# A change to a kernel

A Trainium2 kernel in raw Bass. Each change is traced through the code before it is run; then its result is given, and at the end why.

## The inputs

From the reference program:

~~~python
kernel_name = 'mk_lm_tower_d1_tok_ids256_r4_1c4cf9'
~~~

The reference program's inputs, by name, type and shape:

~~~text
x: int32 [8, 256]
L0_tok_byte_embed: float32 [64, 32]
L0_tok_channel_embed: float32 [4, 32]
L0_tok_start_token: float32 [32]
L0_tok_in_w: float32 [64, 32]
L0_tok_in_b: float32 [64]
L0_tok_conv_w: float32 [6, 64, 64, 3]
L0_tok_conv_b: float32 [6, 64]
L0_tok_pw_w: float32 [6, 64, 64]
L0_tok_pw_b: float32 [6, 64]
L0_tok_out1_w: float32 [64, 64]
L0_tok_out1_b: float32 [64]
L0_tok_out2_w: float32 [64, 64]
L0_tok_out2_b: float32 [64]
L0_attn_Q: float32 [8, 64, 64]
L0_attn_E: float32 [8, 64, 64]
L0_ffn_ln1_w: float32 [64]
L0_ffn_ln2_w: float32 [64]
L0_ffn_wq: float32 [64, 64]
L0_ffn_wk: float32 [32, 64]
L0_ffn_wv: float32 [32, 64]
L0_ffn_wo: float32 [64, 64]
L0_ffn_router_w: float32 [8, 64]
L0_ffn_w1: float32 [8, 170, 64]
L0_ffn_w2: float32 [8, 64, 170]
L0_ffn_w3: float32 [8, 170, 64]
~~~

## The kernel

This version passes the check below. Parts that the changes do not touch are left out, as marked.

~~~python
import concourse.bass as bass
from concourse import mybir
from contextlib import ExitStack
import numpy as np
B, T, C, V, EMB = 8, 256, 64, 64, 32
LAYERS, TAPS, PAD = 6, 3, 64
HEADS = 8
NH, NKV, HD = 4, 2, 16
NE, HID, MAIN = 8, 170, 128
REM = HID - MAIN
PAIRS, TILES, P = 4, 16, 128
RC = 3
# ... lines 13 to 18 left out
ATT_SCALE, FFN_SCALE, HH_SCALE = 64.0, 16.0, 4.0
def tower(nc, x, tcn_w, tcn_b, out2_b, emb, in_b, attn_q, attn_e, qkv_w, wo_t, ln1, ln2, router,
          w1m, w1r, w3m, w3r, w2m, w2r, cos_t, sin_t, out):
    f32, f16, bf16, i32 = mybir.dt.float32, mybir.dt.float16, mybir.dt.bfloat16, mybir.dt.int32
# ... lines 23 to 27 left out
    with ctx:
        def sb(name, shape, dt=f32):
            return ctx.enter_context(nc.sbuf_tensor(name, shape, dt))
        def sem(name):
            return ctx.enter_context(nc.semaphore(name))
        banks = ctx.enter_context(nc.psum_tensor("bank", [P, 8, 512], f32))
        bank = [banks[:, i, :] for i in range(8)]
# ... lines 35 to 57 left out
        ident16 = sb("ident16", [P, P], f16)
        identb = sb("identb", [P, P], bf16)
        trimul = sb("trimul", [P, 64])
# ... lines 61 to 64 left out
        L = sb("L", [P, TILES, V])
        h = sb("h", [P, TILES, V])
        cen = sb("cen", [P, 2, 4, V])
        sqr = sb("sqr", [P, 2, 4, V])
# ... lines 69 to 83 stand in the diff
        hh = shared[:, 0:RING * 512].rearrange("p (j c) -> p j c", j=RING)
        hhx = shared[:, RING * 512:RING * 512 + CH * 512].bitcast(f16) \
            .rearrange("p (j w c) -> p j w c", j=CH, w=2)
        qT = sb("qT", [P, 2, 4, 512])
        oT = sb("oT", [P, 2, 4, P])
        oTx = sb("oTx", [P, 2, 2, 4, P], f16)
        ewx = sb("ewx", [P, 2, 4, C], f16)
# ... lines 91 to 95 left out
        WOH = 2 * C + 2
# ... lines 97 to 102 left out
        rot = sb("rot", [P, 4, 96])
        qst = sb("qst", [P, 2, 4, 6, 6, HD], bf16)
# ... lines 105 to 142 left out
        names = ["ld_tok", "ld_emb", "ld_tcn0", "ld_tcn1", "ld_lns", "ld_attn", "ld_ffn", "ld_w1", "ld_w3", "ld_w2", "stored", "wlow_ready", "high_cast", "lns_ready",
                 "gchain", "consts", "memz", "bd_zero", "vchain", "embc_ready", "table_ps", "table_ready",
# ... lines 145 to 153 stand in the diff
                 "rexp_ready", "gate_ready", "a_ps", "b_ps", "sil_ready", "hh_ready", "w2_ps", "mix_ready",
# ... lines 155 to 161 stand in the diff
        GATE_STEPS = ((3, 4, 6), (14, 15, 16), (25, 26, 27), (30, 31, 34))
        ROUTE_BANK = ((1, 0), (1, 0), (2, 256), (2, 288))
        A_BANK, B_BANK, DOWN_BANK, SUM_BANK, LAST_BANK = (0, 4), (3, 5), (6, 1), 2, (0, 7)
# ... lines 165 to 171 left out
        def _(sp):
# ... lines 173 to 216 left out
            for n_ in range(NH):
                c0 = WOH * (n_ // 2) + C * (n_ % 2)
# ... lines 219 to 226 left out
        def _(pool):
            n = [0]
            def link(ins):
                n[0] += 1
                ins.then_inc(S["gchain"], 1)
                pool.wait_ge(S["gchain"], n[0])
            made = [0]
            def const(ins):
                made[0] += 1
                ins.then_inc(S["consts"], 1)
                pool.wait_ge(S["consts"], made[0])
# ... lines 238 to 266 left out
            link(nc.gpsimd.memset(trimul[:, :], 1.0))
            for half in range(2):
                q = slice(64 * half, 64 * half + 64)
                const(nc.gpsimd.affine_select(out=trimul[q, :], in_=trimul[q, :], compare_op=ALU.is_ge, fill=0.0, base=0,
# ... lines 271 to 279 stand in the diff
                const(nc.gpsimd.affine_select(out=m[:, :, :], in_=m[:, :, :], compare_op=ALU.is_ge, fill=NEG, base=0,
# ... lines 281 to 290 left out
            def split(dst, src, ready):
                link(nc.gpsimd.tensor_copy(dst[:, :, 0, :], src))
                nc.gpsimd.tensor_tensor(dst[:, :, 1, :], src, dst[:, :, 0, :], ALU.subtract).then_inc(S[ready], 1)
            def inverse_root(dst, src, p, before, ready):
                g4 = slice(4 * p, 4 * p + 4)
                pool.wait_ge(S[before], p + 1)
# ... lines 297 to 300 left out
            def first_split(p):
# ... lines 302 to 308 stand in the diff
                nc.gpsimd.tensor_tensor(h[:, g4, :], L[:, g4, :], stat[:, 1, g4].unsqueeze(2)
                                        .to_broadcast([P, 4, V]), ALU.subtract).then_inc(S["h_ready"], 1)
            def variance2_root(p):
                inverse_root(12, 11, p, "var2_ready", "rstd2_ready")
# ... lines 313 to 318 left out
            def square2_root(p):
                inverse_root(6, 5, p, "q1_ready", "rinv_ready")
            def second_split(p):
                pool.wait_ge(S["hr_ready"], p + 1)
                if p:
                    pool.wait_ge(S["trh_ps"], p)
                split(shlB[:, :, :, :], hrB[:, :, :], "hsplit_ready")
            def third_root(p):
                inverse_root(8, 7, p, "ss_ready", "r2_ready")
            def third_split(p):
# ... lines 329 to 335 stand in the diff
                link(nc.gpsimd.tensor_tensor(m[:, :, 0:2, :], m[:, :, 0:2, :], m[:, :, 2:4, :], ALU.add))
# ... lines 337 to 344 left out
            def low_part(u):
# ... lines 346 to 348 left out
                    pool.wait_ge(S["w2_ps"], 16 * (n_ - 1) + 4 * FREED[i] + 4)
# ... lines 350 to 370 stand in the diff
                qk = rq[:, :, 0:96]
# ... lines 372 to 378 left out
                nc.gpsimd.tensor_scalar(vaug[:, TILES - 4:TILES, :, 0:HD],
                                        rq[:, :, 96:128].rearrange("p a (n e) -> p a n e", e=HD), 1.0 / FFN_SCALE,
                                        None, ALU.mult).then_inc(S["v2_ready"], 1)
                pool.wait_ge(S["v2_ready"], 1)
            first_parts = [0]
            def pair_parts(p):
# ... lines 385 to 395 left out
                r6 = rope[:, :, :].rearrange("p a (n e) -> p a n e", e=HD)
                t6 = rot[:, :, :].rearrange("p a (n e) -> p a n e", e=HD)
                d_ = qst[:, p % 2, :, :, :, :]
                q_, k_ = slice(0, 4), slice(4, 6)
# ... lines 400 to 405 left out
            def pair_copies(p):
                d_ = qst[:, p % 2, :, :, :, :]
                q_, k_ = slice(0, 4), slice(4, 6)
# ... lines 409 to 413 left out
            def low_rows(g):
                pool.wait_ge(S["o_high"], g + 1)
                nc.gpsimd.tensor_tensor(oTx[:, g % 2, 1, :, :], oT[:, g % 2, :, :], oTx[:, g % 2, 0, :, :],
                                        ALU.subtract).then_inc(S["o_low"], 1)
                pool.wait_ge(S["o_low"], g + 1)
            for g in range(TILES):
                p, s = g // 4, g % 4
                if g:
# ... lines 422 to 440 stand in the diff
            pair_parts(2)
            second_split(3)
# ... lines 443 to 472 left out
        def _(act):
# ... lines 474 to 533 left out
            def exponentials(p):
                act.wait_ge(S["lsub_ready"], p + 1)
                if p >= 2:
# ... lines 537 to 590 stand in the diff
                    act.wait_ge(S["e_ps"], g - 1)
                nc.scalar.copy(oTx[:, g % 2, 0, :, :], oT[:, g % 2, :, :]).then_inc(S["o_high"], 1)
            def h_rows(p):
                act.wait_ge(S["trh_ps"], p + 1)
                nc.scalar.copy(hTs[:, 4 * p:4 * p + 4, :].rearrange("p a b -> p (a b)"),
                               bank[QKV_BANK[p]][:, 0:256].bitcast(f16)).then_inc(S["hTs_ready"], 1)
            def stacked(g):
# ... lines 598 to 603 stand in the diff
            q_out(0, 2)
            q_out(0, 3)
            outer_out(0)
            exponentials(0)
# ... lines 608 to 636 stand in the diff
                act.wait_ge(S["p2_ps"], 3 * b + u + 1)
# ... lines 638 to 641 left out
            def y_rows(b):
# ... lines 643 to 645 left out
                nc.scalar.copy(yT[:, b % 2, :], bank[7][:, 0:T]).then_inc(S["yT_ready"], 1)
# ... lines 647 to 658 left out
            def second_copies():
                d_ = qst[:, 1, :, :, :, :]
                q_, k_ = slice(0, 4), slice(4, 6)
# ... lines 662 to 718 left out
        def _(dve):
            n = [0]
            def link(ins):
                n[0] += 1
                ins.then_inc(S["vchain"], 1)
                dve.wait_ge(S["vchain"], n[0])
# ... lines 725 to 824 left out
            def ln0_b(p):
                centre(p, L[:, 4 * p:4 * p + 4, :], cen[:, p % 2], sqr[:, p % 2], 3, "var_ready")
# ... lines 827 to 830 left out
            def ln0_c(p):
                g4 = slice(4 * p, 4 * p + 4)
# ... lines 833 to 843 stand in the diff
            def mask_omega(g):
# ... lines 845 to 859 stand in the diff
                if p:
                    dve.wait_ge(S["hr_ready"], p)
                centre(p, h[:, 4 * p:4 * p + 4, :], cenB[:, :, :], sqrB[:, :, :], 11, "var2_ready")
            def last_centre():
                g4 = slice(TILES - 4, TILES)
                h_ = h[:, g4, :]
                dve.wait_ge(S["hr_ready"], 3)
# ... lines 867 to 886 left out
            def ln2_c(p):
                g4 = slice(4 * p, 4 * p + 4)
                dve.wait_ge(S["rstd2_ready"], p + 1)
                link(V_.tensor_tensor(xf[:, g4, :], cenB[:, :, :], bc4(stat[:, 12, g4]), ALU.mult))
                link(V_.tensor_tensor(stat[:, 10, g4], stat[:, 12, g4], stat[:, 12, g4], ALU.mult))
                link(V_.tensor_tensor(stat[:, 10, g4], stat[:, 10, g4], stat[:, 9, g4], ALU.mult))
                V_.tensor_scalar(stat[:, 5, g4], stat[:, 10, g4], 1.0 / V, 1e-6, ALU.mult, ALU.add) \
                    .then_inc(S["q1_ready"], 1)
            def ln2_d(p):
                g4 = slice(4 * p, 4 * p + 4)
                dve.wait_ge(S["rinv_ready"], p + 1)
                if p:
                    dve.wait_ge(S["hsplit_ready"], p)
                V_.tensor_tensor(hrB[:, :, :], xf[:, g4, :], bc4(stat[:, 6, g4]), ALU.mult) \
                    .then_inc(S["hr_ready"], 1)
            def rotary(p):
                dve.wait_ge(S["qkv_ps"], p + 1)
                if p == 2:
                    dve.wait_ge(S["parts1_ready"], 6)
                src = bank[QKV_BANK[p]][:, :].rearrange("p (a c) -> p a c", a=4)
                qk = src[:, :, 0:96]
                for d in range(2):
                    def half(ap, k):
# ... lines 910 to 943 stand in the diff
            last_residual(2)
            last_residual(3)
            logits_out(0)
            dve.wait_ge(S["logits_read"], 1)
            ln0_b(0)
            ln0_a(0)
# ... lines 950 to 957 stand in the diff
            ln0_a(1)
            ln0_b(1)
# ... lines 960 to 972 stand in the diff
                if g == 6:
# ... lines 974 to 1003 stand in the diff
                d_ = nms[:, b % 2, :, 0:3 * NH].rearrange("p a (n k) -> p a n k", k=3)
# ... lines 1005 to 1009 left out
                V_.tensor_tensor(d_[:, :, :, 2], r_, d_[:, :, :, 1], ALU.subtract).then_inc(S["nms_ready"], 1)
# ... lines 1011 to 1016 left out
            def shares(b):
# ... lines 1018 to 1020 left out
                for half, b_ in enumerate((2, 7)):
                    heads = slice(2 * half, 2 * half + 2)
# ... lines 1023 to 1209 left out
        def _(pe):
            def mm(out_, l_, r_, a, z, skip=False):
                return nc.tensor.matmul(out_, l_, r_, start=a, stop=z, skip_group_check=skip)
# ... lines 1213 to 1289 left out
            def prep(p):
                pe.wait_ge(S["s_ready"], p + 1)
                pe.wait_ge(S["consts"], 3)
# ... lines 1293 to 1299 stand in the diff
                                            s2[:, p % 2, a, :, :].rearrange("p a b -> p (a b)"), identf[:, :])
                r.then_inc(S["tr32_ps"], 1)
# ... lines 1302 to 1383 stand in the diff
                    r = nc.tensor.transpose(b_[:, 64 * a:64 * a + 64].bitcast(f16),
                                            shlB[:, a, :, :].rearrange("p a b -> p (a b)"), ident16[:, :])
                r.then_inc(S["trh_ps"], 1)
            def qkv(p):
                pe.wait_ge(S["hTs_ready"], p + 1)
# ... lines 1389 to 1394 left out
                r.then_inc(S["qkv_ps"], 1)
            def stack(g):
                p = g // 4
                if p >= 2:
                    pe.wait_ge(S["parts2_ready"], 6 * (p - 1))
                elif p == 1:
# ... lines 1401 to 1409 stand in the diff
                    pe.wait_ge(S["rq_ready"], 1)
                for n_ in range(6):
                    r = nc.tensor.transpose(bank[stack_bank(g)][0:96, 64 * n_:64 * n_ + 64].bitcast(bf16),
                                            qst[:, p % 2, g % 4, n_, :, :].rearrange("p a b -> p (a b)"),
                                            identb[:, :])
                r.then_inc(S["stk_ps"], 1)
            def scores_for_max(b, u):
# ... lines 1417 to 1429 stand in the diff
                        r = mm(o[:, P * n_:P * n_ + P], qkT[:, 2 * b, n_, :], qkT[:, 2 * b, NH + n_ // 2, :],
# ... lines 1431 to 1438 left out
            def max_rows(b):
# ... lines 1440 to 1442 left out
                if b == 0:
                    pe.wait_ge(S["stk_ready"], 3)
# ... lines 1445 to 1447 left out
                r.then_inc(S["nmT_ps"], 1)
            def scores_shifted(b, u):
# ... lines 1450 to 1456 stand in the diff
                    pe.wait_ge(S["exp2_ready"], U - 1)
                o = bank[5 + U % 2]
# ... lines 1459 to 1473 left out
            def values(b):
                pe.wait_ge(S["exp2_ready"], 3 * b + 3)
                if b < 6:
                    pe.wait_ge(S["v_ready"], b // 2 + 1)
# ... lines 1478 to 1484 stand in the diff
                for n_ in range(NH):
                    o = bank[7][32 * n_:32 * n_ + 32, 0:T]
                    c0 = T * (n_ % 2)
# ... lines 1488 to 1491 left out
            def out_rows(b):
                pe.wait_ge(S["yT_ready"], b + 1)
# ... lines 1494 to 1500 stand in the diff
                        r = mm(bank[b_][:, WOH * a:WOH * a + WOH], yT[rows_, b % 2, P * a:P * a + P],
                               wo_sb[rows_, c0:c0 + WOH], True, True)
                r.then_inc(S["wo_ps"], 1)
            def f_transposed(p, b_):
                pe.wait_ge(S["fsplit_ready"], p + 1)
                if p == 0:
                    pe.wait_ge(S["stk_ready"], TILES)
                elif p == 1:
                    pe.wait_ge(S["rexp_in"], 1)
                elif p == 2:
                    pe.wait_ge(S["ym_ready"], TILES)
                else:
                    pe.wait_ge(S["rexp_in"], 3)
# ... lines 1514 to 1520 stand in the diff
                c_ = ROUTE_BANK[p][1]
# ... lines 1522 to 1534 left out
            query(0, 3)
            outer_sums(0)
            omega(0)
# ... lines 1538 to 1567 stand in the diff
            project(TILES - 1)
            rows(2)
# ... lines 1570 to 1612 left out
            def down(n_, k, t_):
# ... lines 1614 to 1625 left out
                parts = ((0, 0), (0, 1), (1, 0))
# ... lines 1627 to 1730 left out
def kernel(**inputs):
# ... lines 1732 to 1749 left out
    scale = _np.repeat(_np.array([0.25] * NH + [1.0] * NKV, _np.float32), HD)[None] / FFN_SCALE
    cos_t = (_np.tile(_np.cos(ang), (1, NH + NKV)) * scale).astype(_np.float32)
    sin_t = (_np.tile(_np.sin(ang) * sign, (1, NH + NKV)) * scale).astype(_np.float32)
# ... lines 1753 to 1759 stand in the diff
        "router": t["ffn_router_w"].T,
# ... lines 1761 to 1775 left out
~~~

## The check

Each version is built for the chip and then run in the instruction-level simulator with its race detector on. The run must end, and the outputs must be finite and agree with the reference within bounds. A version can fail by a data race, a semaphore race, a deadlock, NaN or inf, wrong values, a read of memory that it has not written, or a refusal by the build. The simulator fills memory that was never written with NaN and refuses most reads of bytes that still belong to an earlier tile.

## Change 1, to the kernel above

~~~diff
--- before.py
+++ after.py
@@ -69,15 +69,14 @@
         ex = sb("ex", [P, 2, 4, V])
         stat = sb("stat", [P, 16, TILES])
         s2 = sb("s2", [P, 2, 4, 2, V])
-        shl = sb("shl", [P, 2, 4, 4, V], f16)
+        shl = sb("shl", [P, 2, 4, 2, V], f16)
         qw = sb("qw", [P, 4, P])
         qwh = sb("qwh", [P, 2, 4, P], f16)
         ew = sb("ew", [P, 4, C])
         sTs = sb("sTs", [P, TILES, P], f16)
         shared = sb("shared", [P, 12288])
-        bdT = shared[:, 0:4096].rearrange("p (n u) -> p n u", u=P)
-        bdS = shared[:, 4096:8192].rearrange("p (n u) -> p n u", u=P)
-        bdM = shared[:, 8192:11264].rearrange("p (b k u) -> p b k u", k=3, u=P)
+        sTd = shared[:, 0:1024].rearrange("p (x t) -> p x t", x=2)
+        Ms = shared[:, 1024:1792].rearrange("p (x b k u) -> p x b k u", x=2, k=3, u=C)
         om = shared[:, 11264:12288].rearrange("p (a c) -> p a c", a=2)
         rq = shared[:, 8704:9216].rearrange("p (a c) -> p a c", c=P)
         RING = 6
@@ -145,9 +144,9 @@
                  "pads_ready", "ids_ready", "ids_ps", "selb_ready", "x0_ready", "onehot_ready", "emb_ps", "x_ready", "conv_ps", "hid_ready", "out_gelu", "pw_ps", "pw_gelu",
                  "out1_ps", "logits_ps", "logits_read", "lsub_ready", "exp_ready", "lsum_ready", "ln_ready",
                  "var_ready", "rstd_ready", "s_ready", "shl0_ready", "shl_ready", "h_ready", "tr32_ps", "tr16_ps",
-                 "sTs_ready", "twice_ready", "bdT_ready", "bdS_ready", "bdS0_ready", "twice0_ready", "M_ps", "M_ready", "q_ps", "q_ready", "om_ps",
+                 "sTs_ready", "turned_ready", "M_ps", "M_ready", "q_ps", "q_ready", "om_ps",
                  "om_ready", "o_ps", "o_ready", "o_high", "o_low", "e_ps", "h2_ready", "cen3_ready", "var2_ready", "rstd2_ready",
-                 "q1_ready", "rinv_ready", "hr_ready", "hsplit_ready", "rq_ready", "v2_ready", "parts1_ready", "copies1_ready", "trh_ps", "hTs_ready", "qkv_ps", "rope_ready",
+                 "q1_ready", "rinv_ready", "hr_ready", "hsplit_ready", "rq_ready", "v2_ready", "parts0_ready", "copies0_ready", "parts1_ready", "copies1_ready", "trh_ps", "hTs_ready", "qkv_ps", "rope_ready",
                  "parts2_ready", "v_ready", "split_ready", "stk_ps", "stk_ready", "p1_ps", "max_ready", "nms_ready",
                  "nmT_ps", "nmT_ready", "p2_ps", "exp2_ready", "y_ps", "yT_ready", "wo_ps", "x2_ready", "ym_ready",
                  "ss_ready", "r2_ready", "fs_ready", "fsplit_ready", "trf_ps", "fTs_ready", "rt_ps", "rexp_in",
@@ -155,7 +154,8 @@
                  "sum_ps", "added", "odd_mixed", "last_acc", "last_odd", "fin_ready", "wts_ready", "w1cast", "w2_scaled", "w2_cast", "hx_ready", "hi_ready", "lo_ready",
                  "wt_zero_low", "wt_zero_high"]
         S = {n: sem(n) for n in names}
-        QKV_BANK = (5, 5, 2, 1)
+        QKV_BANK = (3, 3, 7, 1)
+        QUERY_BANK = ((2, 3, 2, 3), (3, 0, 3, 0), (3, 0, 3, 0), (0, 0, 0, 1))
         STACK_B = {(1, 0): 6, (1, 1): 7, (2, 1): 8, (2, 2): 9, (3, 0): 10, (3, 1): 11, (4, 1): 12, (4, 2): 13,
                    (5, 0): 14, (5, 1): 15}
         RMS_SQUARE, RMS_ROWS = {4: 0, 5: 1, 7: 2}, {5: 0, 6: 1, 8: 2}
@@ -271,9 +271,6 @@
                                         pattern=[[1, 64]], channel_multiplier=-1))
             const(nc.gpsimd.memset(neghalf[:, :], -0.5))
             pool.wait_ge(S["onehot_ready"], PAIRS)
-            const(nc.gpsimd.memset(bdT[:, :, :], 0.0))
-            const(nc.gpsimd.memset(bdS[:, :, :], 0.0))
-            const(nc.gpsimd.memset(bdM[:, :, :, :], 0.0))
             for m in (mask_t, mask_s):
                 link(nc.gpsimd.memset(m[:, :, :], 0.0))
             for m, sgn in ((mask_t, -1), (mask_s, 1)):
@@ -302,7 +299,7 @@
                 pool.wait_ge(S["s_ready"], p + 1)
                 if p >= 2:
                     pool.wait_ge(S["M_ps"], p - 1)
-                split(shl[:, p % 2, :, 1:3, :], s2[:, p % 2, :, 0, :], "shl_ready")
+                split(shl[:, p % 2, :, :, :], s2[:, p % 2, :, 0, :], "shl_ready")
             def first_h(p):
                 g4 = slice(4 * p, 4 * p + 4)
                 pool.wait_ge(S["ln_ready"], 1)
@@ -329,7 +326,7 @@
                 pool.wait_ge(S["fs_ready"], p + 1)
                 if p >= 2:
                     pool.wait_ge(S["trf_ps"], p - 1)
-                split(shl[:, p % 2, :, 1:3, :], s2[:, p % 2, :, 0, :], "fsplit_ready")
+                split(shl[:, p % 2, :, :, :], s2[:, p % 2, :, 0, :], "fsplit_ready")
             def head_sum(b):
                 pool.wait_ge(S["ym_ready"], 2 * b + 2)
                 m = ym[:, b % 2, :, :, :]
@@ -350,21 +347,7 @@
                 nc.gpsimd.tensor_tensor(hhx[:, i, 1, :], hh[:, u % RING, :], hhx[:, i, 0, :],
                                         ALU.subtract).then_inc(S["lo_ready"], 1)
                 pool.wait_ge(S["lo_ready"], u + 1)
-            def first_twice():
-                pool.wait_ge(S["shl0_ready"], 1)
-                nc.gpsimd.tensor_copy(shl[:, 0, :, 0:4:3, :], shl[:, 0, :, 1:3, :]).then_inc(S["twice0_ready"], 1)
-                pool.wait_ge(S["twice0_ready"], 1)
-            def first_chunk_rows():
-                pool.wait_ge(S["s_ready"], 1)
-                for i, (src, dst) in enumerate(((0, 0), (1, 1), (0, 1), (1, 0))):
-                    sq = slice(64 * src, 64 * src + 64)
-                    dq = slice(64 * dst, 64 * dst + 64)
-                    o = bdS[dq, 0:8, dq].rearrange("p (a cc) i -> p a cc i", cc=2)[:, :, src, :]
-                    nc.gpsimd.tensor_copy(o, s2[sq, 0, :, dst, :]).then_inc(S["bdS0_ready"], 1)
-                    pool.wait_ge(S["bdS0_ready"], i + 1)
             variance_root(0)
-            first_twice()
-            first_chunk_rows()
             variance_root(1)
             def last_rotary():
                 pool.wait_ge(S["rq_ready"], 1)
@@ -422,19 +405,20 @@
                     low_rows(g - 1)
                 if s == 0 and p + 1 < PAIRS:
                     first_split(p + 1)
+                if s == 0 and p >= 2:
+                    second_split(p - 2)
                 if g == 4:
                     first_h(0)
                 if s == 1 and p:
                     first_h(p)
-                    if p:
-                        variance2_root(p - 1)
                 if s == 2 and p:
-                    square2_root(p - 1)
+                    variance2_root(p - 1)
                 if s == 3:
                     if p:
-                        second_split(p - 1)
+                        square2_root(p - 1)
                     if p + 2 < PAIRS:
                         variance_root(p + 2)
+            second_split(2)
             low_rows(TILES - 1)
             pair_parts(1)
             last_roots()
@@ -537,54 +521,31 @@
                     act.wait_ge(S["lsum_ready"], p - 1)
                 nc.scalar.activation(ex[:, p % 2, :, :], L[:, 4 * p:4 * p + 4, :], ACT.Exp) \
                     .then_inc(S["exp_ready"], 1)
-            def chunk_rows(p):
-                act.wait_ge(S["s_ready"], p + 1)
-                act.wait_ge(S["consts"], 9)
-                for src in range(2):
-                    for dst in range(2):
-                        sq = slice(64 * src, 64 * src + 64)
-                        dq = slice(64 * dst, 64 * dst + 64)
-                        o = bdS[dq, 8 * p:8 * p + 8, dq].rearrange("p (a cc) i -> p a cc i", cc=2)[:, :, src, :]
-                        r = nc.scalar.copy(o, s2[sq, p % 2, :, dst, :])
-                r.then_inc(S["bdS_ready"], 1)
-            def rows_twice(p):
-                act.wait_ge(S["shl_ready"], p)
-                nc.scalar.copy(shl[:, p % 2, :, 0:4:3, :], shl[:, p % 2, :, 1:3, :]) \
-                    .then_inc(S["twice_ready"], 1)
             def turned_rows(p):
                 act.wait_ge(S["tr32_ps"], p + 1)
-                for hf in range(2):
-                    q = slice(64 * hf, 64 * hf + 64)
-                    r = nc.scalar.copy(bdT[q, 8 * p:8 * p + 8, q], bank[0][q, :].rearrange("p (a u) -> p a u", u=64))
-                    if p == 0 and hf == 0:
-                        sixteen_turned(p)
-                r.then_inc(S["bdT_ready"], 1)
-                if p:
-                    sixteen_turned(p)
+                nc.scalar.copy(sTd[:, p % 2, :], bank[0][:, :]).then_inc(S["turned_ready"], 1)
             def sixteen_turned(p):
                 act.wait_ge(S["tr16_ps"], p + 1)
                 nc.scalar.copy(sTs[:, 4 * p:4 * p + 4, :].rearrange("p a b -> p (a b)"),
                                bank[1][:, 0:256].bitcast(f16)).then_inc(S["sTs_ready"], 1)
             def outer_out(p):
                 act.wait_ge(S["M_ps"], p + 1)
-                for hf in range(2):
-                    q = slice(64 * hf, 64 * hf + 64)
-                    r = nc.scalar.copy(bdM[q, 2 * p:2 * p + 2, :, q],
-                                       bank[1][q, 0:384].rearrange("p (b k j) -> p b k j", b=2, k=3))
-                r.then_inc(S["M_ready"], 1)
+                nc.scalar.copy(Ms[:, p % 2, :, :, :].rearrange("p b k j -> p (b k j)"), bank[1][:, 0:384]) \
+                    .then_inc(S["M_ready"], 1)
             def q_out(p, a):
                 act.wait_ge(S["q_ps"], 4 * p + a + 1)
                 if p == 0 and a == 0:
                     act.wait_ge(S["wlow_ready"], 2)
                 if p >= 2:
                     act.wait_ge(S["o_ps"], 4 * (p - 1))
-                nc.scalar.mul(qT[:, p % 2, a, :], bank[2 + a % 2][:, :], 1.0 / ATT_SCALE).then_inc(S["q_ready"], 1)
+                nc.scalar.mul(qT[:, p % 2, a, :], bank[QUERY_BANK[p][a]][:, :], 1.0 / ATT_SCALE) \
+                    .then_inc(S["q_ready"], 1)
             def o_out(g):
                 act.wait_ge(S["o_ps"], g + 1)
                 if g >= 2:
                     act.wait_ge(S["o_low"], g - 1)
                 nc.scalar.mul(oT[:, g % 2, :, :].rearrange("p a (cc t) -> p cc a t", cc=2),
-                              bank[6][:, :].rearrange("p (cc a t) -> p cc a t", cc=2, a=4), 1.0 / ATT_SCALE) \
+                              banks[:, 6:8, 0:256].rearrange("p cc (a t) -> p cc a t", a=4), 1.0 / ATT_SCALE) \
                     .then_inc(S["o_ready"], 1)
                 act.wait_ge(S["o_ready"], g + 1)
                 if g >= 2:
@@ -598,6 +559,14 @@
                 act.wait_ge(S["stk_ps"], g + 1)
                 nc.scalar.copy(qkT[:, g, :, :].rearrange("p a b -> p (a b)"),
                                bank[stack_bank(g)][0:96, 0:384].bitcast(bf16)).then_inc(S["stk_ready"], 1)
+            def first_copies():
+                d_ = qst[:, 0, :, :, :, :]
+                q_, k_ = slice(0, 4), slice(4, 6)
+                for heads, dst, src, parts in ((q_, 1, 0, 1), (q_, 2, 0, 1), (k_, 3, 0, 1), (k_, 5, 0, 1), (q_, 4, 3, 2),
+                                               (k_, 4, 1, 3)):
+                    act.wait_ge(S["parts0_ready"], parts)
+                    nc.scalar.copy(d_[:, :, heads, dst, :], d_[:, :, heads, src, :]).then_inc(S["copies0_ready"], 1)
+            sixteen_turned(0)
             turned_rows(0)
             q_out(0, 0)
             q_out(0, 1)
@@ -608,29 +577,30 @@
             exponentials(1)
             for g in range(TILES):
                 p, s = g // 4, g % 4
-                if s == 3 and p + 1 < PAIRS:
+                if s == 2 and p + 1 < PAIRS:
+                    q_out(p + 1, 0)
+                o_out(g)
+                if s == 1 and p + 1 < PAIRS:
+                    sixteen_turned(p + 1)
+                    turned_rows(p + 1)
+                if s == 1 and p >= 2:
+                    h_rows(p - 2)
+                if g == 13:
+                    first_copies()
+                if s == 2 and p + 1 < PAIRS:
+                    q_out(p + 1, 1)
+                    outer_out(p + 1)
+                    q_out(p + 1, 2)
                     q_out(p + 1, 3)
-                o_out(g)
                 if g == 2:
                     exponentials(2)
                     exponentials(3)
                 if g == 3:
                     act.wait_ge(S["lsum_ready"], PAIRS)
                     nc.scalar.activation(stat[:, 1, :], stat[:, 0, :], ACT.Ln).then_inc(S["ln_ready"], 1)
-                if s == 0 and p + 1 < PAIRS:
-                    chunk_rows(p + 1)
-                if s == 0 and p >= 2:
-                    h_rows(p - 2)
-                if s == 1 and p + 1 < PAIRS:
-                    rows_twice(p + 1)
-                    turned_rows(p + 1)
-                if s == 2 and p + 1 < PAIRS:
-                    q_out(p + 1, 0)
-                    q_out(p + 1, 1)
-                    outer_out(p + 1)
-                    q_out(p + 1, 2)
-                if p == PAIRS - 1:
-                    stacked(s)
+                if g >= TILES - 2:
+                    stacked(2 * (g - TILES + 2))
+                    stacked(2 * (g - TILES + 2) + 1)
                 if g == 11:
                     nc.scalar.activation(warm[:, :], vcol[:, :], ACT.Exp)
             def probs(b, u):
@@ -833,11 +803,7 @@
                 dve.wait_ge(S["rstd_ready"], p + 1)
                 if p >= 2:
                     dve.wait_ge(S["shl_ready"], max(p - 2, 1))
-                    dve.wait_ge(S["M_ps"], p - 1)
-                    if p == 2:
-                        dve.wait_ge(S["bdS0_ready"], 4)
-                    else:
-                        dve.wait_ge(S["bdS_ready"], p - 2)
+                    dve.wait_ge(S["o_ps"], 4 * (p - 1))
                 V_.tensor_tensor(s2[:, p % 2, :, :, :], cen[:, p % 2, :, :].unsqueeze(2).to_broadcast([P, 4, 2, V]),
                                  stat[:, 4, g4].unsqueeze(2).unsqueeze(2).to_broadcast([P, 4, 2, V]), ALU.mult) \
                     .then_inc(S["s_ready"], 1)
@@ -845,15 +811,15 @@
                 dve.wait_ge(S["om_ps"], g + 1)
                 if g >= 2:
                     dve.wait_ge(S["o_ps"], g - 1)
-                V_.tensor_tensor(om[:, g % 2, :].rearrange("p (a t) -> p a t", t=64),
-                                 bank[4][:, :].rearrange("p (a t) -> p a t", t=64),
-                                 trimul[:, :].unsqueeze(1).to_broadcast([P, 8, 64]), ALU.mult) \
+                V_.tensor_tensor(om[:, g % 2, :].rearrange("p (x j t) -> p x j t", x=2, t=64),
+                                 banks[:, 4:6, 0:256].rearrange("p x (j t) -> p x j t", t=64),
+                                 trimul[:, :].unsqueeze(1).unsqueeze(1).to_broadcast([P, 2, 4, 64]), ALU.mult) \
                     .then_inc(S["om_ready"], 1)
             def ln2_a(p):
                 g4 = slice(4 * p, 4 * p + 4)
                 dve.wait_ge(S["e_ps"], 4 * p + 4)
                 dve.wait_ge(S["h_ready"], p + 1)
-                V_.tensor_tensor(h[:, g4, :], h[:, g4, :], bank[7][:, 0:256].rearrange("p (a c) -> p a c", a=4),
+                V_.tensor_tensor(h[:, g4, :], h[:, g4, :], bank[2][:, 0:256].rearrange("p (a c) -> p a c", a=4),
                                  ALU.add).then_inc(S["h2_ready"], 1)
                 dve.wait_ge(S["h2_ready"], p + 1)
             def ln2_b(p):
@@ -910,34 +876,27 @@
                         return ap.rearrange("p a (n two e) -> p a n two e", two=2, e=8)[:, :, :, k, :]
                     link(V_.tensor_tensor(half(rot[:, :, :], d), half(qk, 1 - d), half(sin4[:, :, :], d), ALU.mult))
                 link(V_.tensor_tensor(qk, qk, cos4[:, :, :], ALU.mult))
-                dve.wait_ge(S["consts"], 13)
+                dve.wait_ge(S["consts"], 10)
                 V_.tensor_scalar(vaug[:, 4 * p:4 * p + 4, :, 0:HD],
                                  src[:, :, 96:128].rearrange("p a (n e) -> p a n e", e=HD), 1.0 / FFN_SCALE, None,
                                  ALU.mult)
                 V_.tensor_tensor(rope[:, :, :], qk, rot[:, :, :], ALU.add).then_inc(S["v_ready"], 1)
                 dve.wait_ge(S["v_ready"], p + 1)
-            def exact_parts(p):
-                if p >= 2:
-                    dve.wait_ge(S["stk_ps"], 4 * (p - 1))
+            def exact_parts():
                 r6 = rope[:, :, :].rearrange("p a (n e) -> p a n e", e=HD)
                 t6 = rot[:, :, :].rearrange("p a (n e) -> p a n e", e=HD)
-                d_ = qst[:, p % 2, :, :, :, :]
-                link(V_.tensor_copy(d_[:, :, :, 0, :], r6))
+                d_ = qst[:, 0, :, :, :, :]
+                V_.tensor_copy(d_[:, :, :, 0, :], r6).then_inc(S["parts0_ready"], 1)
+                dve.wait_ge(S["parts0_ready"], 1)
                 link(V_.tensor_tensor(t6, r6, d_[:, :, :, 0, :], ALU.subtract))
-                link(V_.tensor_copy(d_[:, :, 0:4, 3, :], t6[:, :, 0:4, :]))
-                link(V_.tensor_copy(d_[:, :, 4:6, 1, :], t6[:, :, 4:6, :]))
-            def exact_parts_end(p):
-                t6 = rot[:, :, :].rearrange("p a (n e) -> p a n e", e=HD)
-                d_ = qst[:, p % 2, :, :, :, :]
-                V_.tensor_tensor(d_[:, :, 0:4, 5, :], t6[:, :, 0:4, :], d_[:, :, 0:4, 3, :], ALU.subtract)
-                V_.tensor_tensor(d_[:, :, 4:6, 2, :], t6[:, :, 4:6, :], d_[:, :, 4:6, 1, :], ALU.subtract)
-                V_.tensor_copy(d_[:, :, 0:4, 1, :], d_[:, :, 0:4, 0, :])
-                V_.tensor_copy(d_[:, :, 0:4, 2, :], d_[:, :, 0:4, 0, :])
-                V_.tensor_copy(d_[:, :, 0:4, 4, :], d_[:, :, 0:4, 3, :])
-                V_.tensor_copy(d_[:, :, 4:6, 3, :], d_[:, :, 4:6, 0, :])
-                V_.tensor_copy(d_[:, :, 4:6, 5, :], d_[:, :, 4:6, 0, :])
-                V_.tensor_copy(d_[:, :, 4:6, 4, :], d_[:, :, 4:6, 1, :]).then_inc(S["split_ready"], 1)
-                dve.wait_ge(S["split_ready"], min(p, 2) + 1)
+                V_.tensor_copy(d_[:, :, 0:4, 3, :], t6[:, :, 0:4, :]).then_inc(S["parts0_ready"], 1)
+                V_.tensor_copy(d_[:, :, 4:6, 1, :], t6[:, :, 4:6, :]).then_inc(S["parts0_ready"], 1)
+                dve.wait_ge(S["parts0_ready"], 3)
+                V_.tensor_tensor(d_[:, :, 0:4, 5, :], t6[:, :, 0:4, :], d_[:, :, 0:4, 3, :], ALU.subtract) \
+                    .then_inc(S["split_ready"], 1)
+                V_.tensor_tensor(d_[:, :, 4:6, 2, :], t6[:, :, 4:6, :], d_[:, :, 4:6, 1, :], ALU.subtract) \
+                    .then_inc(S["split_ready"], 1)
+                dve.wait_ge(S["split_ready"], 2)
             dve.wait_ge(S["ld_tcn1"], 80)
             last_residual(0)
             last_residual(1)
@@ -950,8 +909,8 @@
             logits_out(1)
             ln0_c(0)
             dve.wait_ge(S["s_ready"], 1)
-            link(V_.tensor_copy(shl[:, 0, :, 1, :], s2[:, 0, :, 0, :]))
-            V_.tensor_tensor(shl[:, 0, :, 2, :], s2[:, 0, :, 0, :], shl[:, 0, :, 1, :], ALU.subtract) \
+            link(V_.tensor_copy(shl[:, 0, :, 0, :], s2[:, 0, :, 0, :]))
+            V_.tensor_tensor(shl[:, 0, :, 1, :], s2[:, 0, :, 0, :], shl[:, 0, :, 0, :], ALU.subtract) \
                 .then_inc(S["shl0_ready"], 1)
             logits_out(2)
             logits_out(3)
@@ -960,13 +919,14 @@
             dve.wait_ge(S["consts"], 6)
             for g in range(TILES):
                 p, s = g // 4, g % 4
-                if g not in (11, 15):
-                    mask_omega(g)
+                mask_omega(g)
                 if g == 1:
                     ln0_a(2)
                     exp_sum(0)
                     exp_sum(1)
                     ln0_a(3)
+                if g == 2:
+                    ln0_b(2)
                 if g == 3:
                     exp_sum(2)
                     exp_sum(3)
@@ -974,30 +934,26 @@
                     link(V_.memset(nms[:, :, :, :], 0.0))
                 if s == 0 and p + 1 < PAIRS:
                     ln0_c(p + 1)
+                if g == 12:
+                    exact_parts()
+                if s == 0 and p >= 2 or g == 5:
+                    ln2_a(p - 1)
                 if s == 1 and p:
-                    ln2_a(p - 1)
                     ln2_b(p - 1)
-                if s == 2:
-                    if p:
-                        ln2_c(p - 1)
-                    if p >= 2:
-                        mask_omega(g + 1)
-                        ln2_d(p - 1)
-                        rotary(p - 2)
-                if s == 3:
-                    if p == 1:
-                        ln2_d(0)
-                    if p + 2 < PAIRS:
-                        ln0_b(p + 2)
-                    if p == 2:
-                        exact_parts(0)
-                        exact_parts_end(0)
+                if s == 2 and p:
+                    ln2_c(p - 1)
+                if s == 3 and p:
+                    ln2_d(p - 1)
+                if s == 3 and p >= 2:
+                    rotary(p - 2)
+                if g == 7:
+                    ln0_b(3)
             def row_max(b):
                 for u in range(3):
                     dve.wait_ge(S["p1_ps"], 3 * b + u + 1)
                     g, h0, nh = (2 * b, 0, 4) if u == 0 else (2 * b + 1, 2 * (u - 1), 2)
                     V_.tensor_reduce(nmx[:, g, h0:h0 + nh],
-                                     bank[3 + (3 * b + u) % 2][:, :].rearrange("p (n s) -> p n s", n=nh),
+                                     bank[4 - (3 * b + u) % 2][:, :].rearrange("p (n s) -> p n s", n=nh),
                                      AX, ALU.max, negate=True).then_inc(S["max_ready"], 1)
                 dve.wait_ge(S["max_ready"], 3 * b + 3)
                 src, r_ = nmx[:, 2 * b:2 * b + 2, :], nmr[:, b % 2, :, :]
@@ -1293,7 +1249,8 @@
                 if p == 0:
                     pe.wait_ge(S["out_gelu"], 2)
                 else:
-                    pe.wait_ge(S["bdT_ready"], p)
+                    pe.wait_ge(S["turned_ready"], p)
+                    pe.wait_ge(S["q_ready"], 4 * p)
                     pe.wait_ge(S["M_ready"], p)
                 for a in range(4):
                     r = nc.tensor.transpose(bank[0][:, P * a:P * a + P],
@@ -1302,82 +1259,100 @@
                 pe.wait_ge(S["shl_ready" if p else "shl0_ready"], max(p, 1))
                 for a in range(4):
                     r = nc.tensor.transpose(bank[1][:, 64 * a:64 * a + 64].bitcast(f16),
-                                            shl[:, p % 2, a, 1:3, :].rearrange("p a b -> p (a b)"), ident16[:, :])
+                                            shl[:, p % 2, a, :, :].rearrange("p a b -> p (a b)"), ident16[:, :])
                 r.then_inc(S["tr16_ps"], 1)
             def outer_sums(p):
                 pe.wait_ge(S["sTs_ready"], p + 1)
-                if p == 0:
-                    pe.wait_ge(S["twice0_ready"], 1)
-                else:
-                    pe.wait_ge(S["twice_ready"], p)
                 for hf in range(2):
                     for k in range(3):
-                        o = bank[1][:, 64 * (3 * hf + k):64 * (3 * hf + k) + 64]
+                        c0 = 64 * (3 * hf + k)
                         parts = [(2 * hf, 64 if k == 0 else P)] + ([(2 * hf + 1, 64)] if k == 2 else [])
                         prods = [(a, rows, x_, w_) for a, rows in parts for x_, w_ in ((0, 0), (0, 1), (1, 0))]
                         for i, (a, rows, x_, w_) in enumerate(prods):
-                            r = mm(o, shl[0:rows, p % 2, a, 2 * x_:2 * x_ + 2, :].rearrange("p a b -> p (a b)"),
-                                   shl[0:rows, p % 2, a, 1 + w_, :], i == 0, i == len(prods) - 1)
+                            for cols_ in (lo_, hi_):
+                                r = mm(bank[1][cols_, c0:c0 + 64], shl[0:rows, p % 2, a, x_, :],
+                                       shl[0:rows, p % 2, a, w_, :], i == 0, i == len(prods) - 1, True)
                 r.then_inc(S["M_ps"], 1)
             def query(p, a):
                 pe.wait_ge(S["sTs_ready"], p + 1)
                 if p == 0 and a == 0:
                     pe.wait_ge(S["wts_ready"], 1)
                     pe.wait_ge(S["out_gelu"], PAIRS)
-                if 4 * p + a >= 2:
-                    pe.wait_ge(S["q_ready"], 4 * p + a - 1)
+                if p == 0 and a >= 2:
+                    pe.wait_ge(S["q_ready"], a - 1)
+                if p in (1, 2):
+                    if a == 1:
+                        pe.wait_ge(S["turned_ready"], p + 1)
+                    else:
+                        pe.wait_ge(S["q_ready"], 4 * p + max(a - 1, 0))
+                if p == 3:
+                    if a == 0:
+                        pe.wait_ge(S["turned_ready"], 4)
+                    elif a == 3:
+                        pe.wait_ge(S["M_ready"], 4)
+                    else:
+                        pe.wait_ge(S["q_ready"], 4 * p + a)
                 rhs = sTs[:, 4 * p:4 * p + 4, :].rearrange("p a b -> p (a b)")
                 for w in range(2):
-                    r = mm(bank[2 + a % 2][:, :], qwh[:, w, a, :], rhs, w == 0, w == 1)
+                    r = mm(bank[QUERY_BANK[p][a]][:, :], qwh[:, w, a, :], rhs, w == 0, w == 1)
                 r.then_inc(S["q_ps"], 1)
             def omega(g):
                 p = g // 4
                 pe.wait_ge(S["q_ready"], 4 * p + 4)
-                pe.wait_ge(S["bdT_ready"], p + 1)
+                pe.wait_ge(S["turned_ready"], p + 1)
                 if g == 0:
-                    pe.wait_ge(S["logits_read"], 1)
+                    pe.wait_ge(S["logits_read"], 2)
                 if g >= 1:
                     pe.wait_ge(S["om_ready"], g)
-                for cc in range(2):
+                for x, rows_ in enumerate((lo_, hi_)):
+                    for cc, cols_ in enumerate((lo_, hi_)):
+                        t0 = P * (g % 4) + 64 * cc
+                        r = mm(bank[4 + x][cols_, 0:256].rearrange("p (j t) -> p j t", j=4),
+                               sTd[rows_, p % 2, t0:t0 + 64], qT[rows_, p % 2, :, t0:t0 + 64], True, True, True)
+                r.then_inc(S["om_ps"], 1)
+            def carried(g, phase):
+                p = g // 4
+                if phase == 0:
+                    pe.wait_ge(S["M_ready"], p + 1)
+                    if g == 0:
+                        pe.wait_ge(S["logits_read"], 4)
+                    else:
+                        pe.wait_ge(S["o_ready"], g)
+                for x, rows_ in enumerate((lo_, hi_)):
+                    cc = (1 - x, x)[phase]
+                    k = 2 * (g % 2) + cc
+                    if k == 0:
+                        continue
+                    first = phase == 0
                     t0 = P * (g % 4) + 64 * cc
-                    r = mm(bank[4][:, 256 * cc:256 * cc + 256].rearrange("p (a t) -> p a t", a=4),
-                           bdT[:, 2 * g + cc, :], qT[:, p % 2, :, t0:t0 + 64], True, True)
-                r.then_inc(S["om_ps"], 1)
+                    q_ = qT[rows_, p % 2, :, t0:t0 + 64].rearrange("p (a h) t -> p a h t", h=2)
+                    for h2, cols_ in enumerate((lo_, hi_)):
+                        o = bank[6 + cc][cols_, P * x:P * x + P].rearrange("p (a t) -> p a t", a=2)
+                        mm(o, Ms[rows_, p % 2, (g // 2) % 2, k - 1, :], q_[:, :, h2, :], first, False, True)
             def attend(g):
                 p = g // 4
                 pe.wait_ge(S["om_ready"], g + 1)
-                if p == 0:
-                    pe.wait_ge(S["bdS0_ready"], 4)
-                else:
-                    pe.wait_ge(S["bdS_ready"], p)
-                pe.wait_ge(S["M_ready"], p + 1)
-                if g == 0:
-                    pe.wait_ge(S["logits_read"], 3)
-                if g >= 1:
-                    pe.wait_ge(S["o_ready"], g)
-                for cc in range(2):
-                    k = 2 * (g % 2) + cc
-                    o = bank[6][:, 256 * cc:256 * cc + 256]
-                    t0 = P * (g % 4) + 64 * cc
-                    r = mm(o, bdS[:, 2 * g + cc, :], om[:, g % 2, 256 * cc:256 * cc + 256], True, k == 0)
-                    if k:
-                        r = mm(o.rearrange("p (a t) -> p a t", a=4), bdM[:, g // 2, k - 1, :],
-                               qT[:, p % 2, :, t0:t0 + 64], False, True)
+                pe.wait_ge(S["s_ready"], p + 1)
+                for cc, rows_ in enumerate((lo_, hi_)):
+                    o_ = om[rows_, g % 2, :].rearrange("p (a h t) -> p a h t", h=2, t=64)
+                    for h2, cols_ in enumerate((lo_, hi_)):
+                        r = mm(bank[6 + cc][cols_, 0:256].rearrange("p (a t) -> p a t", a=4), s2[rows_, p % 2, g % 4, 0, :],
+                               o_[:, :, h2, :], 2 * (g % 2) + cc == 0, True, True)
                 r.then_inc(S["o_ps"], 1)
             def project(g):
                 pe.wait_ge(S["o_low"], g + 1)
                 if g == 0:
-                    pe.wait_ge(S["logits_read"], 4)
+                    pe.wait_ge(S["q_ready"], 3)
                 if g % 4 == 0 and g:
                     pe.wait_ge(S["h2_ready"], g // 4)
                 for a in range(4):
                     for n, (x_, w_) in enumerate(((0, 0), (0, 1), (1, 0))):
-                        r = mm(bank[7][:, 64 * (g % 4):64 * (g % 4) + 64], oTx[:, g % 2, x_, a, :], ewx[:, w_, a, :],
+                        r = mm(bank[2][:, 64 * (g % 4):64 * (g % 4) + 64], oTx[:, g % 2, x_, a, :], ewx[:, w_, a, :],
                                a == 0 and n == 0, a == 3 and n == 2)
                 r.then_inc(S["e_ps"], 1)
             def rows(p):
                 pe.wait_ge(S["hsplit_ready"], p + 1)
-                before = (("logits_read", 2), ("v_ready", 1), ("q_ready", TILES), ("stk_ready", 8))[p]
+                before = (("q_ready", 3 * PAIRS), ("v_ready", 1), ("o_ready", TILES), ("stk_ready", 8))[p]
                 pe.wait_ge(S[before[0]], before[1])
                 b_ = bank[QKV_BANK[p]]
                 for a in range(4):
@@ -1401,9 +1376,10 @@
                     pe.wait_ge(S["parts1_ready"], 6)
                     pe.wait_ge(S["copies1_ready"], 6)
                 else:
-                    pe.wait_ge(S["split_ready"], 1)
+                    pe.wait_ge(S["split_ready"], 2)
+                    pe.wait_ge(S["copies0_ready"], 6)
                 if g < 2:
-                    pe.wait_ge(S[("bdT_ready", "M_ready")[g]], PAIRS)
+                    pe.wait_ge(S["q_ready"], TILES)
                 else:
                     pe.wait_ge(S["stk_ready"], g - 1 if g < 4 else g)
                 if g == 8:
@@ -1417,13 +1393,13 @@
                 pe.wait_ge(S["stk_ready"], 2 * b + (1 if u == 0 else 2))
                 U = 3 * b + u
                 if U == 0:
-                    pe.wait_ge(S["consts"], 14)
-                    pe.wait_ge(S["q_ready"], TILES)
+                    pe.wait_ge(S["consts"], 11)
+                    pe.wait_ge(S["om_ready"], TILES)
                 if U == 1:
-                    pe.wait_ge(S["om_ready"], TILES)
+                    pe.wait_ge(S["v_ready"], 2)
                 if U >= 2:
                     pe.wait_ge(S["max_ready"], U - 1)
-                o = bank[3 + U % 2]
+                o = bank[4 - U % 2]
                 if u == 0:
                     mm(o[:, :], identb[:, :], mask_t[:, :, :].rearrange("p a b -> p (a b)"), True, False)
                     for n_ in range(NH):
@@ -1450,7 +1426,7 @@
                 pe.wait_ge(S["nmT_ready"], b + 1)
                 U = 3 * b + u
                 if U == 0:
-                    pe.wait_ge(S["v_ready"], 2)
+                    pe.wait_ge(S["om_ready"], TILES)
                 if U == 1:
                     pe.wait_ge(S["o_ready"], TILES)
                 if U >= 2:
@@ -1478,7 +1454,7 @@
                 else:
                     pe.wait_ge(S["v2_ready"], 1)
                 if b == 0:
-                    pe.wait_ge(S["h2_ready"], PAIRS)
+                    pe.wait_ge(S["v_ready"], 3)
                 else:
                     pe.wait_ge(S["yT_ready"], b)
                     pe.wait_ge(S["ym_ready"], 2 * b)
@@ -1494,7 +1470,7 @@
                 if b:
                     pe.wait_ge(S["ym_ready"], 2 * b)
                 else:
-                    pe.wait_ge(S["v_ready"], 3)
+                    pe.wait_ge(S["h2_ready"], PAIRS)
                     pe.wait_ge(S["ld_ffn"], 12 * 16)
                 for a in range(2):
                     for rows_, c0, b_ in ((lo_, 0, 2), (hi_, WOH, 7)):
@@ -1514,7 +1490,7 @@
                     pe.wait_ge(S["fin_ready"], 2)
                 for a in range(4):
                     r = nc.tensor.transpose(bank[b_][:, 64 * a:64 * a + 64].bitcast(f16),
-                                            shl[:, p % 2, a, 1:3, :].rearrange("p a b -> p (a b)"), ident16[:, :])
+                                            shl[:, p % 2, a, :, :].rearrange("p a b -> p (a b)"), ident16[:, :])
                 r.then_inc(S["trf_ps"], 1)
             def routed(p, b_):
                 pe.wait_ge(S["fTs_ready"], p + 1)
@@ -1538,30 +1514,30 @@
             pe.wait_ge(S["ld_attn"], 48)
             for g in range(TILES):
                 p, s = g // 4, g % 4
-                if s == 0 and p >= 2:
-                    rows(p - 2)
-                if s == 3 and p + 1 < PAIRS:
-                    query(p + 1, 3)
-                    attend(g)
-                    omega(g + 1)
-                else:
-                    if g + 1 < TILES:
-                        omega(g + 1)
-                    attend(g)
                 if s == 2 and p + 1 < PAIRS:
                     query(p + 1, 0)
-                    outer_sums(p + 1)
+                carried(g, 0)
+                if g + 1 < TILES:
+                    omega(g + 1)
+                carried(g, 1)
+                attend(g)
+                if s == 1 and p + 1 < PAIRS:
+                    prep(p + 1)
+                if s == 1 and p >= 2:
+                    rows(p - 2)
+                if s == 2 and p + 1 < PAIRS:
+                    query(p + 1, 1)
                 if g:
                     project(g - 1)
-                if s == 1 and p + 1 < PAIRS:
-                    prep(p + 1)
                 if s == 2 and p + 1 < PAIRS:
-                    query(p + 1, 1)
+                    outer_sums(p + 1)
                     query(p + 1, 2)
-                if s == 1 and p >= 2:
+                    query(p + 1, 3)
+                if g in (11, 14):
                     qkv(p - 2)
-                if p == PAIRS - 1:
-                    stack(s)
+                if g >= TILES - 2:
+                    stack(2 * (g - TILES + 2))
+                    stack(2 * (g - TILES + 2) + 1)
             scores_for_max(0, 0)
             scores_for_max(0, 1)
             scores_for_max(0, 2)
@@ -1753,7 +1729,7 @@
     arrs = {
         "x": a["x"], "tcn_w": tcn_w, "tcn_b": tcn_b, "out2_b": t["tok_out2_b"][None, :], "emb": emb,
         "in_b": t["tok_in_b"][None, :],
-        "attn_q": t["attn_Q"].transpose(1, 0, 2).reshape(C, HEADS * C),
+        "attn_q": t["attn_Q"].reshape(2, 4, C, C).transpose(2, 1, 0, 3).reshape(C, HEADS * C),
         "attn_e": t["attn_E"].transpose(0, 2, 1),
         "qkv_w": cat(t["ffn_wq"].T, t["ffn_wk"].T, t["ffn_wv"].T),
         "wo_t": t["ffn_wo"].T, "ln1": t["ffn_ln1_w"][:, None], "ln2": t["ffn_ln2_w"][:, None],
~~~

### Trace

1. The diff, hunk by hunk.
 - `shl` loses its doubled copies. `bdT/bdS/bdM` become `sTd` (`shared` 0:1024) and `Ms` (1024:1792).
 - Semaphore names: `turned_ready`, `parts0_ready` and `copies0_ready` come in; the bd and twice names go.
 - `QKV_BANK` becomes (3,3,7,1); `QUERY_BANK` is new.
 - Pool: three `consts` memsets, `first_twice` and `first_chunk_rows` go; the splits and roots move.
 - Act: `turned_rows`, `outer_out`, `q_out` and `o_out` change, `first_copies` is new, and the loop is reordered.
 - DVE: `ln0_c` waits on `o_ps`; `mask_omega` reads banks 4 and 5; `ln2_a` reads bank 2; `exact_parts` is split; the loop is reordered; `row_max` swaps parity.
 - PE: `prep`, `outer_sums`, `query`, `omega`, `carried`, `attend`, `project`, `rows`, `stack`, the scores, `values` and `out_rows` change, and the loop is reordered.
 - Host: `attn_q` columns are reordered.

2. Head layout. `reshape(2,4,C,C).transpose(2,1,0,3)` puts head 4x+j in slice j, half x, so `qT[rows x, j]` is head 4x+j. `omega` writes `bank[4 + x][cols_ cc]` as (j t), and `mask_omega` stores (x j t), so the flat index is the head. `attend` reads `(a h t)`, so head 2a+h goes to partition half h, column block a. `carried` takes j=2a+h and writes column `P*x`+64a, which is block 2x+a: the same place. `oT` keeps its old meaning, so `attn_e` still fits.

3. Does M stay right? `Ms` is 768 columns = 2·2·3·64. `outer_sums` writes each M into both partition halves at c0=64(3hf+k), and `outer_out` copies 384 columns. For g=1, k=2 and 3 read `Ms` index 1 and 2; M is symmetric. `sTd` has both halves because `s2` still carries the duplicate that `prep` transposes. Values agree.

4. Accumulation bits. Phase 0 starts bank 7 columns 0:128 (x=0, cc=1) and bank 6 columns 128:256 (x=1, cc=0). Phase 1 writes the other halves with start False. The Trainium skill's PSUM page says a first matmul clears bits over the whole bank in the quadrants it writes, and an unflagged write onto clear bits overwrites. So phase 1 overwrites and `attend` adds. For even g, cc=0 has k=0, both phases skip it, and `attend` starts with True. In `outer_sums` the lo and hi groups use separate quadrants and each finishes before the next group. No stale sum arises.

5. Row tiles. The skill says two different row tiles must not write one bank at once. `omega`: lo rows use bank 4, hi rows bank 5. `attend`: lo uses 6, hi uses 7, matching phase 1. Phase 0 uses them crossed, with `omega(g+1)` between the phases. At g=15 there is no `omega`, so hi rows into bank 6 are followed directly by lo rows into bank 6. Is that a reported conflict? The skill has matmuls starting and completing in program order on one queue, but small tiles overlap, so the hardware concern stands; whether the simulator reports it for one engine is not shown. This remains open as a modest risk.

6. Bank hand-offs. `prep(p)` waits `turned_ready` p, `q_ready` 4p and `M_ready` p: banks 0 and 1 are free. `query(1,0)` bank 3 waits `q_ready` 4; `query(1,1)` bank 0 waits `turned_ready` 2; (1,2) waits 5; (1,3) waits 6, which covers a=1. For p=3, bank 0 waits `turned_ready` 4, then 13, 14; bank 1 waits `M_ready` 4. `rows(0)` on bank 3 waits `q_ready` 12, and queries of p=3 avoid bank 3. `project(0)` on bank 2 waits `q_ready` 3, past its last query (0,2). `rows(2)` on bank 7 waits `o_ready` 16. Each is closed.

7. Logits banks. The old waits 1, 2, 3, 4 went with banks 4, 5, 6, 7. `omega(0)` now waits 2 for banks 4 and 5; `carried(0, 0)` waits 4 for 6 and 7.

8. Slot reuse. `ln0_c(2)` waits `o_ps` 4, so attends 0..3 have read `s2[:, 0]`; `ln0_c(3)` waits 8. `q_out(2, a)` waits `o_ps` 4. `turned_rows(p)` follows `tr32_ps`, which PE issues after every omega of p-2. `om` waits `o_ps` g-1. `first_split(2)` waits `M_ps` 1.

9. Deadlock, p=1 to p=2. At g=6 PE runs `query(2,0)`, carried, omega, attend, `query(2,1)`, `project(5)`, `outer_sums(2)`, `query(2,2)`, `query(2,3)`. Act runs `q_out(2,0)`, `o_out(6)`, `q_out(2,1)`, `outer_out(2)`, then the other two. The waits 9 and 10 are met in that order. DVE at g=5 does `ln2_a(0)`, needing `e_ps` 4 (PE g=4) and `h_ready` 1 (Pool g=4); `project(4)` at g=5 waits `h2_ready` 1, already supplied. `variance2_root` at g=6 follows `ln2_b(0)` at g=5; `square2_root(0)` at g=7 feeds `ln2_d(0)` there; `ln0_b(3)` then feeds `variance_root(3)`, and `ln0_c(3)` at g=8 follows.

10. Late loop. `second_split(0)` Pool g=8, `rows(0)` g=9, `h_rows(0)` act g=9, `qkv(0)` g=11, `rotary(0)` DVE g=11, `exact_parts` g=12, `first_copies` act g=13, `stack(0)` g=14 waiting `split_ready` 2 and `copies0_ready` 6. `rows(1)` at g=13 waits `v_ready` 1; `qkv(1)` runs at g=14 and `rotary(1)` at g=15. `second_split(2)` comes after the loop and needs `hr_ready` 3 from DVE g=15, placed before `rotary(1)`. No cycle.

11. `parts0_ready`: waits 1, 2, 3 meet increments of one engine in FIFO order, and the copies match the removed `exact_parts_end`: q 1,2 from 0, 4 from 3; k 3,5 from 0, 4 from 1. `consts` drops by three everywhere printed: 13 to 10, 14 to 11; waits 3 and 6 precede the removed memsets.

12. After the loop. Scores use bank 4 (after `om_ready` 16) and bank 3 (after `v_ready` 2), and `row_max` reads with the same parity. Shifted scores use 5 and 6 after `om_ready` and `o_ready` 16. `values(0)` waits `v_ready` 3 for bank 7; the lines placing `qkv(2)` before it are left out. `out_rows(0)` waits `h2_ready` 4 for bank 2.

13. Operands: four-dimensional tensor_tensor patterns with three free dims already occur in `ln0_c`; SBUF shrinks. `shared` 0:1792 was safe to write after `onehot_ready`, and act writes it only behind `tr32_ps`. The riskiest access is the phase-1 write into bank 6, closed for values by the bank-wide bit clear, with the g=15 row-tile adjacency left over. The forecast is a pass.

Verdict before the run: it passes the check (chance of passing: 76 in 100).

### Result

The version failed with a data race.

~~~text
PsumBankConflict: PSUM bank conflict (core 0): PE WRITE(bank) and the earlier PE WRITE(bank) both use PSUM bank 7, partitions 0-31, and nothing orders them: the earlier instruction is PE instruction #303 and engine PE is only synchronized with PE instructions through #302. PSUM collision: two Tensor Engine matmuls from different row tiles (stationary operands at SBUF partitions 0 and 64, tiling mode 64x64) write the same PSUM bank quadrant (partitions 0-63 and 0-63) without ordering. The PE array runs different row tiles of one tiling mode concurrently; on trn2 this is NRT error 1004 (PSUM_COLLISION) at 4 or more fp32 columns per matmul and silently wrong sums at 1-2 columns.
Prior Instruction I-2730 :  PE Matmult wait:S[logits_read]>=4 out=[dt.float32@bank_set+3584:[[4096, 64], [1, 128]]] in=[dt.float32@qT_set+64:[[4096, 64], [1024, 2], [1, 64]], dt.float32@shared_set+1024:[[12288, 64], [1, 64]]] start_tensor_calc=True stop_tensor_calc=False tile_size=(64, 64) tile_position=(0, 0) 
Current Instruction I-2739 :  PE Matmult out=[dt.float32@bank_set+3712:[[4096, 64], [1, 128]]] in=[dt.float32@qT_set+262208:[[4096, 64], [1024, 2], [1, 64]], dt.float32@shared_set+787456:[[12288, 64], [1, 64]]] start_tensor_calc=False stop_tensor_calc=False tile_size=(64, 64) tile_position=(64, 0) 
~~~

## Trying a fix

The message sets two `carried` matmuls of g=0 against each other in bank 7. The prior one is at 3584 = 7·512 and waits `logits_read` 4: phase 0, x=0, rows from partition 0. The current one, at 3712 with stationary offset 787456 = 64·12288 + 1024, is phase 1, x=1, rows from 64. `cc = (1 - x, x)[phase]` thus gives each bank first one row tile, then the other. Step 5 took `omega(g+1)` as the separator, but its `om_ready` 1 proves only `omega(0)` complete, the last PE instruction before phase 0; that fits #302 against #303. Odd g repeats this in bank 6. Phase 1 must wait for phase 0's completion. A count on phase 0's last matmul serves both banks and every g; `attend` then uses phase 1's own row tiles.

~~~diff
--- before.py
+++ after.py
@@ -146,5 +146,5 @@
                  "var_ready", "rstd_ready", "s_ready", "shl0_ready", "shl_ready", "h_ready", "tr32_ps", "tr16_ps",
                  "sTs_ready", "turned_ready", "M_ps", "M_ready", "q_ps", "q_ready", "om_ps",
-                 "om_ready", "o_ps", "o_ready", "o_high", "o_low", "e_ps", "h2_ready", "cen3_ready", "var2_ready", "rstd2_ready",
+                 "om_ready", "carry_ps", "o_ps", "o_ready", "o_high", "o_low", "e_ps", "h2_ready", "cen3_ready", "var2_ready", "rstd2_ready",
                  "q1_ready", "rinv_ready", "hr_ready", "hsplit_ready", "rq_ready", "v2_ready", "parts0_ready", "copies0_ready", "parts1_ready", "copies1_ready", "trh_ps", "hTs_ready", "qkv_ps", "rope_ready",
                  "parts2_ready", "v_ready", "split_ready", "stk_ps", "stk_ready", "p1_ps", "max_ready", "nms_ready",
@@ -1319,4 +1319,6 @@
                     else:
                         pe.wait_ge(S["o_ready"], g)
+                if phase == 1:
+                    pe.wait_ge(S["carry_ps"], g + 1)
                 for x, rows_ in enumerate((lo_, hi_)):
                     cc = (1 - x, x)[phase]
@@ -1329,5 +1331,7 @@
                     for h2, cols_ in enumerate((lo_, hi_)):
                         o = bank[6 + cc][cols_, P * x:P * x + P].rearrange("p (a t) -> p a t", a=2)
-                        mm(o, Ms[rows_, p % 2, (g // 2) % 2, k - 1, :], q_[:, :, h2, :], first, False, True)
+                        r = mm(o, Ms[rows_, p % 2, (g // 2) % 2, k - 1, :], q_[:, :, h2, :], first, False, True)
+                if phase == 0:
+                    r.then_inc(S["carry_ps"], 1)
             def attend(g):
                 p = g // 4
~~~

Phase 0 issues at least two matmuls for every g, so `carry_ps` rises once per g, and phase 1 waits for g + 1. The wait covers both row tiles through the last matmul, as PE completes matmuls in order. Only PE raises and awaits the count, after the matmuls are issued, so no deadlock arises. The change dropped five semaphores and added three, so one more fits. What remains is a later fault that this early stop at g=0 hid. Chance of passing: 80 in 100.

The patched version passed the check.

The pass confirms that one completion wait between the phases removes the reported conflict, in the simulator only, as the patched version was not run on a chip. It cures the fault; in return phase 1, and what follows it on PE, waits until phase 0 is complete. The cause's "each bank first one row tile, then the other" is too wide: at even g, `if k == 0:` skips bank 6 in both phases.

## Why change 1 failed

The Trainium skill's PSUM page gives the deciding rule: different row tiles must not access one PSUM bank at the same time, and software has to order them. Queue order on one engine is not that order.

Before the change, `bdS` and `bdM` supplied all 128 rows to each matmul of `attend`, so this computation had no pair of row tiles.

By the same page a chip raises the collision error if such writes overlap: 128 columns are well above the 4 at which error 1004 appears. Whether `omega(1)` usually keeps the pair apart on a chip was not run; at g=15 no `omega` stands between the phases.

The trace in hindsight. Step 5 went wrong. It stated the rule, then asked only about g=15: "At g=15 there is no `omega`, so hi rows into bank 6 are followed directly by lo rows into bank 6." It assumed without checking that `omega(g+1)` orders the phases elsewhere, though that call's `om_ready` wait counts only work issued before phase 0. Every g has the conflict: bank 7 at even g, banks 6 and 7 at odd g.

The step also left the hazard as "a modest risk" because the checker's reporting was unknown, though it had quoted the rule that forbids it. The printed loops, with no semaphore on `mm` in phase 0, were enough.

Step 13 repeated the error, with only "the g=15 row-tile adjacency left over", and called the bank 6 write "closed for values by the bank-wide bit clear". Clearing bits settles what is accumulated, not whether two row tiles write at once.

To carry over. When matmuls from different row tiles of one tiling mode write one PSUM bank, accumulating or not, list the writers of each bank and quadrant by row tile, and find a completion wait or an explicit drain between different tiles or give each row tile its own bank. An intervening matmul or a wait on earlier work is not that order.
